# A change to a kernel

A Trainium2 kernel in Tile for eight cores. Each change is traced through the code before it is run; then its result is given, and at the end why.

## The inputs

From the reference program:

~~~python
kernel_name = 'mk_sandwich_d1_jaxref_r8_631e5f'
~~~

The reference program's inputs, by name, type and shape, before any split over the cores:

~~~text
L0_attn_x: bfloat16 [4, 512, 256]
L0_attn_Wq1: bfloat16 [256, 128]
L0_attn_Wq2: bfloat16 [128, 512]
L0_attn_Wk1: bfloat16 [256, 128]
L0_attn_Wk2: bfloat16 [128, 512]
L0_attn_Wv: bfloat16 [256, 512]
L0_attn_Wo: bfloat16 [512, 256]
L0_attn_norm_w: bfloat16 [512]
L0_ffn_W1: bfloat16 [6, 1024, 256]
L0_ffn_B1: bfloat16 [6, 1024]
L0_ffn_W2: bfloat16 [6, 256, 1024]
L0_ffn_B2: bfloat16 [6, 256]
L0_ffn_LN_G: bfloat16 [5, 256]
L0_ffn_LN_B: bfloat16 [5, 256]
~~~

## The kernel

This version passes the check below.

~~~python
import numpy as np
import concourse.bass as bass
from concourse import mybir
from concourse.masks import make_identity
AF = mybir.ActivationFunctionType
ALU = mybir.AluOpType
BF = mybir.dt.bfloat16
F32 = mybir.dt.float32
CORES = ("core_a", "core_b", "hbm")
HALO = 96
NT = HALO + 256
D = 256
NB = 6
def input_shard_spec():
    return {
        "L0_attn_x": (("core_a", "core_b"), None, None),
        "L0_ffn_W1": (None, CORES, None),
        "L0_ffn_W2": (None, None, CORES),
        "L0_ffn_B1": (None, CORES),
    }
PW = 514
def kernel(tc, ins, outs):
    nc = tc.nc
    groups = [list(range(8))]
    x = ins["L0_attn_x"]
    out = outs[0]
    mask_src = nc.inline_tensor(
        np.concatenate([np.zeros((128, 1)), np.ones((128, 1))]).astype(np.float32), name="halo_mask")
    with (
        tc.sbuf_pool(name="const", bufs=1) as cp,
        tc.sbuf_pool(name="work", bufs=2) as wp,
        tc.psum_pool(name="ps", bufs=2) as pp,
    ):
        def ph(name="h"):
            return pp.tile([128, 2, 512], F32, tag="h", name=name)
        def py(name="y"):
            return pp.tile([128, 512], F32, tag="y", name=name)
        def pt(dtype=F32, name="t"):
            return pp.tile([128, 512 if dtype == F32 else 1024], dtype, tag="t", name=name)
        half = nc.sync.partition_id() % 2
        x_sb = cp.tile([128, 2, D], BF, name="x_sb")
        x_h = cp.tile([128, D], BF, name="x_h")
        mask = cp.tile([128, 1], F32, name="mask")
        w1s = cp.tile([128, NB, D], BF, name="w1s")
        w2s = cp.tile([128, 2, NB, 128], BF, name="w2s")
        wk1 = cp.tile([128, 2, 128], BF, name="wk1")
        wq1 = cp.tile([128, 2, 128], BF, name="wq1")
        wk2 = cp.tile([128, 512], BF, name="wk2")
        wq2 = cp.tile([128, 512], BF, name="wq2")
        wv = cp.tile([128, 2, 512], BF, name="wv")
        wo = cp.tile([128, 4, D], BF, name="wo")
        prm = cp.tile([32, 128], BF, name="prm")
        bbc = cp.tile([128, 5 * D], BF, name="bbc")
        brow = cp.tile([128, NB * D], BF, name="brow")
        nc.vector.memset(prm[:], 0.0)
        nc.vector.memset(brow[:].bitcast(F32), 0.0)
        nc.sync.dma_start(out=x_sb[:], in_=x[0, bass.ds(half * 256, 256), :].rearrange("(t p) d -> p t d", p=128))
        nc.sync.dma_start(out=x_h[0:HALO, :], in_=x[0, bass.ds(half * (256 - HALO), HALO), :])
        nc.sync.dma_start(out=mask[:], in_=mask_src[bass.ds(half * 128, 128), :])
        nc.scalar.dma_start(out=wk1[:], in_=ins["L0_attn_Wk1"].rearrange("(c p) m -> p c m", p=128))
        nc.scalar.dma_start(out=wk2[:], in_=ins["L0_attn_Wk2"][:, :])
        nc.scalar.dma_start(out=prm[6:16, :], in_=ins["L0_ffn_LN_G"].rearrange("n (r p) -> (n r) p", p=128))
        nc.scalar.dma_start(out=prm[16:20, :], in_=ins["L0_attn_norm_w"].rearrange("(r p) -> r p", p=128))
        nc.scalar.dma_start(out=prm[0:6, :], in_=ins["L0_ffn_B1"][:, :])
        nc.sync.dma_start(out=wv[:], in_=ins["L0_attn_Wv"].rearrange("(c p) m -> p c m", p=128))
        nc.sync.dma_start(out=wq1[:], in_=ins["L0_attn_Wq1"].rearrange("(c p) m -> p c m", p=128))
        nc.sync.dma_start(out=wq2[:], in_=ins["L0_attn_Wq2"][:, :])
        nc.sync.dma_start(out=w1s[:], in_=ins["L0_ffn_W1"].rearrange("n h d -> h n d"))
        for c in range(2):
            nc.sync.dma_start(out=w2s[:, c], in_=ins["L0_ffn_W2"][:, c * 128:(c + 1) * 128, :].rearrange("n d h -> d n h"))
        nc.sync.dma_start(out=bbc[:], in_=ins["L0_ffn_LN_B"].rearrange("(o n) d -> o (n d)", o=1).partition_broadcast(128))
        nc.sync.dma_start(out=brow[0:1, :], in_=ins["L0_ffn_B2"].rearrange("(o n) d -> o (n d)", o=1))
        nc.sync.dma_start(out=brow[1:2, D:], in_=ins["L0_ffn_LN_B"].rearrange("(o n) d -> o (n d)", o=1))
        nc.sync.dma_start(out=wo[:], in_=ins["L0_attn_Wo"].rearrange("(c p) m -> p c m", p=128))
        ident = cp.tile([128, 128], BF, name="ident")
        make_identity(nc, ident[:])
        nhalf = cp.tile([128, 1], F32, name="nhalf")
        nc.gpsimd.memset(nhalf[:], -0.5)
        quarter = cp.tile([128, 1], F32, name="quarter")
        nc.gpsimd.memset(quarter[:], 0.25)
        hlf = cp.tile([128, 1], F32, name="hlf")
        nc.gpsimd.memset(hlf[:], 0.5)
        ones2 = cp.tile([128, 128], BF, name="ones2")
        nc.gpsimd.memset(ones2[:], 0.0)
        nc.gpsimd.memset(ones2[0:2, :], 1.0)
        warm = cp.tile([128, 1], F32, name="warm")
        nc.scalar.activation(warm[:], hlf[:], AF.Silu)
        stats = []
        for k in range(4):
            st = cp.tile([128, 9], F32, name=f"st{k}")
            nc.gpsimd.memset(st[:, 6:8], 0.0)
            nc.gpsimd.memset(st[:, 8:9], 256 * 1e-5)
            stats.append(st)
        scount = [0]
        def rpow(v, rows=128):
            r = wp.tile([128, 1], F32, name="rstd", bufs=4)
            nc.gpsimd.tensor_tensor(r[0:rows], v, nhalf[0:rows], op=ALU.pow)
            return r
        def stats_of(src, rows=128, eps=True):
            st = stats[scount[0] % 4]
            scount[0] += 1
            mv = wp.tile([128, 2], F32, name="mv", bufs=4)
            nc.vector.bn_stats(st[0:rows, 0:6], src)
            nc.vector.bn_aggr(mv[0:rows], st[0:rows, 0:9 if eps else 6])
            return mv
        def normed(src, rows=128, msk=None):
            mv = stats_of(src, rows)
            r = rpow(mv[0:rows, 1:2], rows)
            xc = wp.tile([128, D], BF, name="xc", bufs=3)
            nc.vector.tensor_scalar(xc[0:rows], src, mv[0:rows, 0:1], None, op0=ALU.subtract)
            xn = wp.tile([128, D], BF, name="xn", bufs=3)
            if msk is None:
                nc.vector.tensor_scalar(xn[0:rows], xc[0:rows], r[0:rows], None, op0=ALU.mult)
            else:
                nc.vector.tensor_scalar(xn[0:rows], xc[0:rows], r[0:rows], msk, op0=ALU.mult, op1=ALU.mult)
            return xn
        def transposed(xn, rows=128):
            p = pt(BF, name="xTp")
            for c in range(2):
                nc.tensor.transpose(p[:, c * 128:c * 128 + rows], xn[0:rows, c * 128:(c + 1) * 128], ident[0:rows, 0:rows])
            return p
        xnT = cp.tile([128, 2, NT], BF, name="xnT")
        tiles = [(x_sb[:, 0], 128, HALO, None), (x_sb[:, 1], 128, HALO + 128, None), (x_h, HALO, 0, mask)]
        for j, (src, rows, col, msk) in enumerate(tiles):
            xn = normed(src[0:rows, :], rows, None if msk is None else msk[0:rows])
            p = transposed(xn, rows)
            nc.scalar.copy(xnT[:, :, col:col + rows], p[:, 0:256].rearrange("p (c t) -> p c t", c=2)[:, :, 0:rows])
        k1T = cp.tile([128, NT], BF, name="k1T")
        q1T = cp.tile([128, 256], BF, name="q1T")
        p = py(name="k1p")
        for c in range(2):
            nc.tensor.matmul(p[:, 0:NT], wk1[:, c], xnT[:, c, :], start=c == 0, stop=c == 1)
        nc.vector.tensor_copy(k1T[:], p[:, 0:NT])
        p = py(name="q1p")
        for c in range(2):
            nc.tensor.matmul(p[:, 0:256], wq1[:, c], xnT[:, c, HALO:NT], start=c == 0, stop=c == 1)
        nc.vector.tensor_copy(q1T[:], p[:, 0:256])
        pc = cp.tile([128, 32], F32, name="pc")
        gd = cp.tile([128, 10, 128], BF, name="gd")
        negw = cp.tile([128, 4], F32, name="negw")
        wos = cp.tile([128, 4, D], BF, name="wos")
        def params():
            p = pt(BF, name="pT")
            nc.tensor.transpose(p[:, 0:32], prm[:], ident[0:32, 0:32])
            nc.vector.tensor_copy(pc[:], p[:, 0:32])
            nc.vector.tensor_scalar(negw[:], pc[:, 16:20], -0.5, None, op0=ALU.mult)
        mineT = cp.tile([128, NB, PW], BF, name="mineT")
        pieces = [(0, 1), (1, 1), (2, 2), (4, 2)]
        every = [cp.tile([128, 8, n * PW], BF, name=f"every{i}") for i, n in pieces]
        def w_of(i):
            for (s, n), e in zip(pieces, every):
                if s <= i < s + n:
                    return e[:, :, (i - s) * PW:(i - s + 1) * PW]
        def prep(i):
            p = pt(BF, name="wT")
            for c in range(2):
                nc.tensor.transpose(p[:, c * 128:(c + 1) * 128], w1s[:, i, c * 128:(c + 1) * 128], ident[:])
            for c in range(2):
                nc.tensor.transpose(p[:, 256 + c * 128:256 + (c + 1) * 128], w2s[:, c, i, :], ident[:])
            bias = mineT[:, i, 512:514].bitcast(F32)
            if i == 0:
                nc.scalar.copy(mineT[:, i, 0:512], p[:, 0:512])
                nc.vector.tensor_copy(bias, pc[:, 0:1])
            else:
                nc.scalar.copy(mineT[:, i, 256:512], p[:, 256:512])
                for c in range(2):
                    g = pc[:, 4 + i * 2 + c:5 + i * 2 + c]
                    nc.vector.tensor_scalar(mineT[:, i, c * 128:(c + 1) * 128], p[:, c * 128:(c + 1) * 128], g, None, op0=ALU.mult)
                junk = wp.tile([128, D], BF, name="junkb")
                nc.vector.tensor_tensor_reduce(junk[:], w1s[:, i, :], bbc[:, (i - 1) * D:i * D], op0=ALU.mult, op1=ALU.add,
                                               scale=1.0, scalar=pc[:, i:i + 1], accum_out=bias)
                for c in range(2):
                    g = pc[:, 4 + i * 2 + c:5 + i * 2 + c]
                    nc.vector.tensor_scalar(gd[:, (i - 1) * 2 + c], ident[:], g, None, op0=ALU.mult)
        def send(cc, k):
            s, n = pieces[k]
            cc.remote_dma_broadcast_einops(
                every[k][:].bitcast(F32), mineT[:, s:s + n, :].rearrange("p n f -> p (n f)").bitcast(F32), remote_sem=cc.sems[k],
                repeat="R p f -> S p R f")
        oT = cp.tile([128, 4, 256], BF, name="oT")
        def att_c(c):
            cs = slice(c * 128, (c + 1) * 128)
            kv_ps = ph(name="kvp")
            nc.tensor.matmul(kv_ps[:, 0, 0:NT], wk2[:, cs], k1T[:], start=True, stop=True)
            for e in range(2):
                nc.tensor.matmul(kv_ps[:, 1, 0:NT], wv[:, e, cs], xnT[:, e, :], start=e == 0, stop=e == 1)
            q_ps = py(name="qp")
            nc.tensor.matmul(q_ps[:, 0:256], wq2[:, cs], q1T[:], start=True, stop=True)
            f = wp.tile([128, NT], F32, name="f")
            f2 = wp.tile([128, NT], F32, name="f2")
            a = wp.tile([128, NT], F32, name="a")
            kv = wp.tile([128, NT], F32, name="kv")
            h = wp.tile([128, NT], BF, name="hscan")
            q = wp.tile([128, 256], BF, name="q")
            nc.scalar.activation(f[:], kv_ps[:, 0, 0:NT], AF.Tanh, scale=0.5)
            nc.scalar.activation(f2[:], f[:], AF.Tanh, scale=0.25, bias=quarter[:])
            if c % 2:
                nc.vector.tensor_scalar(a[:], f2[:], 0.5, 0.5, op0=ALU.mult, op1=ALU.add)
            else:
                nc.scalar.activation(a[:], f2[:], AF.Identity, scale=0.5, bias=hlf[:])
            nc.scalar.activation(q[:], q_ps[:, 0:256], AF.Silu)
            nc.vector.scalar_tensor_tensor(kv[:], f2[:], 1.0, kv_ps[:, 1, 0:NT], op0=ALU.subtract, op1=ALU.mult)
            nc.vector.tensor_tensor_scan(h[:], a[:], kv[:], 0.0, op0=ALU.mult, op1=ALU.add)
            eng = nc.vector if c == 3 else nc.gpsimd
            eng.tensor_tensor(oT[:, c, :], q[:], h[:, HALO:NT], op=ALU.mult)
        with tc.collective(replica_groups=groups, shared_outs=[e[:] for e in every], sems=4) as cc:
            params()
            prep(0)
            send(cc, 0)
            prep(1)
            send(cc, 1)
            for c in range(4):
                att_c(c)
            prep(2)
            prep(3)
            send(cc, 2)
            prep(4)
            prep(5)
            send(cc, 3)
            for k in range(4):
                cc.wait_inc(cc.sems[k], 16, acquire=[every[k][:]])
        for c in range(4):
            nc.vector.tensor_scalar(wos[:, c], wo[:, c], negw[:, c:c + 1], None, op0=ALU.mult)
        x1 = [None, None]
        xT = [None, None]
        def to_xT(j, xn):
            p = transposed(xn)
            t = wp.tile([128, 2, 128], BF, name="xT", bufs=4)
            nc.vector.tensor_copy(t[:].rearrange("p c t -> p (c t)"), p[:, 0:256])
            xT[j] = t
        def attn_out(j):
            js = slice(j * 128, (j + 1) * 128)
            p = py(name="att")
            for c in range(4):
                nc.tensor.matmul(p[:, 0:256], oT[:, c, js], wos[:, c], start=c == 0, stop=c == 3)
            g = pt(name="gram")
            for c in range(4):
                nc.tensor.matmul(g[:, 0:128], oT[:, c, js], oT[:, c, js], start=c == 0, stop=c == 3)
            mv = stats_of(p[:, 0:256], eps=False)
            junk = wp.tile([128, 128], F32, name="junk")
            ms = wp.tile([128, 1], F32, name="ms")
            nc.vector.tensor_tensor_reduce(junk[:], g[:, 0:128], ident[:], op0=ALU.mult, op1=ALU.add,
                                           scale=1.0, scalar=2048e-6, accum_out=ms[:])
            v2 = wp.tile([128, 1], F32, name="v2")
            nc.vector.scalar_tensor_tensor(v2[:], ms[:], 1e-5 / 2048, mv[:, 1:2], op0=ALU.mult, op1=ALU.add)
            r = rpow(v2[:])
            z = wp.tile([128, D], F32, name="z")
            nc.vector.tensor_scalar(z[:], p[:, 0:256], mv[:, 0:1], None, op0=ALU.subtract)
            xo = cp.tile([128, D], F32, name=f"x1_{j}")
            nc.vector.scalar_tensor_tensor(xo[:], z[:], r[:], x_sb[:, j], op0=ALU.mult, op1=ALU.add)
            x1[j] = xo
            return normed(xo[:])
        o_mine = cp.tile([128, 2, D], BF, name="o_mine")
        o_all = [cp.tile([128, 8, D], BF, name=f"o_all{j}") for j in range(2)]
        def final(j, y):
            mv = stats_of(y[:, 0:256])
            r = rpow(mv[:, 1:2])
            z = wp.tile([128, D], F32, name="z")
            nc.vector.tensor_scalar(z[:], y[:, 0:256], mv[:, 0:1], None, op0=ALU.subtract)
            nc.vector.scalar_tensor_tensor(o_mine[:, j], z[:], r[:], x1[j][:], op0=ALU.mult, op1=ALU.add)
        xn0 = attn_out(0)
        to_xT(0, xn0)
        pend = attn_out(1)
        E = mybir.EngineType
        with tc.manual_schedule(engines={E.PE, E.Activation, E.DVE}):
            for s in range(2 * NB):
                i, j = s // 2, s % 2
                w = w_of(i)
                hp = ph(name="hp")
                hv = hp[:].rearrange("p b (c t) -> p (b c) t", c=4)
                t = xT[j]
                hT = wp.tile([128, 8, 128], BF, name="hT")
                for r in range(8):
                    for c in range(2):
                        nc.tensor.matmul(hv[:, r], w[:, r, c * 128:(c + 1) * 128], t[:, c], start=c == 0, stop=c == 1)
                for r in range(8):
                    nc.scalar.activation(hT[:, r], hv[:, r], AF.Gelu, bias=w[:, r, 512:514].bitcast(F32))
                y = py(name="yf")
                nc.tensor.matmul(y[:, 0:256], ones2[:], brow[:, i * D:(i + 1) * D], start=True, stop=False)
                for c in range(2):
                    nc.tensor.matmul(y[:, c * 128:(c + 1) * 128], t[:, c], ident[:] if i == 0 else gd[:, (i - 1) * 2 + c],
                                     start=False, stop=False)
                for r in range(8):
                    nc.tensor.matmul(y[:, 0:256], hT[:, r], w[:, r, 256:512], start=False, stop=r == 7)
                    if r == 4 and pend is not None:
                        to_xT(1 - j, pend)
                        pend = None
                if i < NB - 1:
                    pend = normed(y[:, 0:256])
                else:
                    final(j, y)
        with tc.collective(replica_groups=groups, shared_outs=[o[:] for o in o_all], sems=2) as cc:
            for j in range(2):
                cc.remote_dma_broadcast_einops(o_all[j][:], o_mine[:, j], remote_sem=cc.sems[j], repeat="R p f -> S p R f")
            for j in range(2):
                cc.wait_inc(cc.sems[j], 16, acquire=[o_all[j][:]])
        ov = out.rearrange("b (h t p) d -> t p (b h) d", t=2, p=128)
        for j in range(2):
            nc.sync.dma_start(out=ov[j], in_=o_all[j][:])
~~~

## The check

Each version is built for the chip and then run in the instruction-level simulator with its race detector on. The run must end, and the outputs must be finite and agree with the reference within bounds. A version can fail by a data race, a semaphore race, a deadlock, NaN or inf, wrong values, a read of memory that it has not written, or a refusal by the build. The simulator fills memory that was never written with NaN and refuses most reads of bytes that still belong to an earlier tile. Tile gives a tile its slot at its first write; tiles of one tag take their slots in the order in which the code first writes them, while other ready work may be reordered; a deadlock over slots is found when the kernel is built. The race detector takes semaphore waits and drains, with what follows from them, as order. Queue order serves between TensorE's matmuls and transposes, except in the row-tile case below; on another engine it does not order a compute instruction's write after an earlier compute instruction's read, whatever the distance. It also counts as data races, when nothing orders them, two engines on one PSUM bank and 32-partition quadrant, reads included; two matmuls from different row tiles of one tiling mode into one bank and quadrant; and two Pool instructions in which different Q7 cores both read or both write the same 16 partitions, the cores being counted from each operand's start partition. A wait on an engine's compute instruction covers its earlier compute instructions. Most reads of SBUF or PSUM bytes last written under another tensor's name are refused, padding included.

## Change 1, to the kernel above

~~~diff
--- before.py
+++ after.py
@@ -18,7 +18,8 @@
         "L0_ffn_W2": (None, None, CORES),
         "L0_ffn_B1": (None, CORES),
     }
-PW = 514
+PW = 512
+SH = 0.5
 def kernel(tc, ins, outs):
     nc = tc.nc
     groups = [list(range(8))]
@@ -50,41 +51,50 @@
         wv = cp.tile([128, 2, 512], BF, name="wv")
         wo = cp.tile([128, 4, D], BF, name="wo")
         prm = cp.tile([32, 128], BF, name="prm")
+        gbc = cp.tile([128, 5 * D], BF, name="gbc")
         bbc = cp.tile([128, 5 * D], BF, name="bbc")
         brow = cp.tile([128, NB * D], BF, name="brow")
         nc.vector.memset(prm[:], 0.0)
-        nc.vector.memset(brow[:].bitcast(F32), 0.0)
+        nc.gpsimd.memset(brow[:].bitcast(F32), 0.0)
+        nc.gpsimd.memset(brow[64:65, 0:D], 1.0)
         nc.sync.dma_start(out=x_sb[:], in_=x[0, bass.ds(half * 256, 256), :].rearrange("(t p) d -> p t d", p=128))
         nc.sync.dma_start(out=x_h[0:HALO, :], in_=x[0, bass.ds(half * (256 - HALO), HALO), :])
         nc.sync.dma_start(out=mask[:], in_=mask_src[bass.ds(half * 128, 128), :])
         nc.scalar.dma_start(out=wk1[:], in_=ins["L0_attn_Wk1"].rearrange("(c p) m -> p c m", p=128))
         nc.scalar.dma_start(out=wk2[:], in_=ins["L0_attn_Wk2"][:, :])
+        nc.scalar.dma_start(out=wq1[:], in_=ins["L0_attn_Wq1"].rearrange("(c p) m -> p c m", p=128))
+        nc.scalar.dma_start(out=wq2[:], in_=ins["L0_attn_Wq2"][:, :])
+        nc.scalar.dma_start(out=prm[0:6, :], in_=ins["L0_ffn_B1"][:, :])
         nc.scalar.dma_start(out=prm[6:16, :], in_=ins["L0_ffn_LN_G"].rearrange("n (r p) -> (n r) p", p=128))
         nc.scalar.dma_start(out=prm[16:20, :], in_=ins["L0_attn_norm_w"].rearrange("(r p) -> r p", p=128))
-        nc.scalar.dma_start(out=prm[0:6, :], in_=ins["L0_ffn_B1"][:, :])
         nc.sync.dma_start(out=wv[:], in_=ins["L0_attn_Wv"].rearrange("(c p) m -> p c m", p=128))
-        nc.sync.dma_start(out=wq1[:], in_=ins["L0_attn_Wq1"].rearrange("(c p) m -> p c m", p=128))
-        nc.sync.dma_start(out=wq2[:], in_=ins["L0_attn_Wq2"][:, :])
         nc.sync.dma_start(out=w1s[:], in_=ins["L0_ffn_W1"].rearrange("n h d -> h n d"))
         for c in range(2):
             nc.sync.dma_start(out=w2s[:, c], in_=ins["L0_ffn_W2"][:, c * 128:(c + 1) * 128, :].rearrange("n d h -> d n h"))
-        nc.sync.dma_start(out=bbc[:], in_=ins["L0_ffn_LN_B"].rearrange("(o n) d -> o (n d)", o=1).partition_broadcast(128))
+        lnb, lng = ins["L0_ffn_LN_B"].rearrange("(o n) d -> o (n d)", o=1), ins["L0_ffn_LN_G"].rearrange("(o n) d -> o (n d)", o=1)
+        nc.sync.dma_start(out=gbc[:], in_=lng.partition_broadcast(128))
+        nc.sync.dma_start(out=bbc[:], in_=lnb.partition_broadcast(128))
+        nc.sync.dma_start(out=wo[:], in_=ins["L0_attn_Wo"].rearrange("(c p) m -> p c m", p=128))
         nc.sync.dma_start(out=brow[0:1, :], in_=ins["L0_ffn_B2"].rearrange("(o n) d -> o (n d)", o=1))
-        nc.sync.dma_start(out=brow[1:2, D:], in_=ins["L0_ffn_LN_B"].rearrange("(o n) d -> o (n d)", o=1))
-        nc.sync.dma_start(out=wo[:], in_=ins["L0_attn_Wo"].rearrange("(c p) m -> p c m", p=128))
+        nc.sync.dma_start(out=brow[32:33, D:], in_=lnb)
+        nc.sync.dma_start(out=brow[64:65, D:], in_=lng)
         ident = cp.tile([128, 128], BF, name="ident")
         make_identity(nc, ident[:])
-        nhalf = cp.tile([128, 1], F32, name="nhalf")
+        nhalf = cp.tile([128, 3], F32, name="nhalf")
         nc.gpsimd.memset(nhalf[:], -0.5)
         quarter = cp.tile([128, 1], F32, name="quarter")
         nc.gpsimd.memset(quarter[:], 0.25)
         hlf = cp.tile([128, 1], F32, name="hlf")
         nc.gpsimd.memset(hlf[:], 0.5)
+        mv3 = cp.tile([128, 3, 2], F32, name="mv3")
+        nc.gpsimd.memset(mv3[:], 1.0)
+        bmg = cp.tile([128, NB, D], BF, name="bmg")
+        nc.gpsimd.memset(bmg[:, 0, :], -1.0)
         ones2 = cp.tile([128, 128], BF, name="ones2")
         nc.gpsimd.memset(ones2[:], 0.0)
-        nc.gpsimd.memset(ones2[0:2, :], 1.0)
-        warm = cp.tile([128, 1], F32, name="warm")
-        nc.scalar.activation(warm[:], hlf[:], AF.Silu)
+        nc.gpsimd.memset(ones2[0:1, :], 1.0)
+        nc.gpsimd.memset(ones2[32:33, :], 1.0)
+        nc.gpsimd.memset(ones2[64:65, :], -SH)
         stats = []
         for k in range(4):
             st = cp.tile([128, 9], F32, name=f"st{k}")
@@ -92,50 +102,33 @@
             nc.gpsimd.memset(st[:, 8:9], 256 * 1e-5)
             stats.append(st)
         scount = [0]
-        def rpow(v, rows=128):
+        def rpow(v):
             r = wp.tile([128, 1], F32, name="rstd", bufs=4)
-            nc.gpsimd.tensor_tensor(r[0:rows], v, nhalf[0:rows], op=ALU.pow)
+            nc.gpsimd.tensor_tensor(r[:], v, nhalf[:, 0:1], op=ALU.pow)
             return r
-        def stats_of(src, rows=128, eps=True):
+        def stats_of(src, rows=128, eps=True, mv=None):
             st = stats[scount[0] % 4]
             scount[0] += 1
-            mv = wp.tile([128, 2], F32, name="mv", bufs=4)
+            if mv is None:
+                mv = wp.tile([128, 2], F32, name="mv", bufs=4)[:]
             nc.vector.bn_stats(st[0:rows, 0:6], src)
             nc.vector.bn_aggr(mv[0:rows], st[0:rows, 0:9 if eps else 6])
             return mv
-        def normed(src, rows=128, msk=None):
-            mv = stats_of(src, rows)
-            r = rpow(mv[0:rows, 1:2], rows)
+        def normed(src):
+            mv = stats_of(src)
+            r = rpow(mv[:, 1:2])
             xc = wp.tile([128, D], BF, name="xc", bufs=3)
-            nc.vector.tensor_scalar(xc[0:rows], src, mv[0:rows, 0:1], None, op0=ALU.subtract)
+            nc.vector.tensor_scalar(xc[:], src, mv[:, 0:1], None, op0=ALU.subtract)
             xn = wp.tile([128, D], BF, name="xn", bufs=3)
-            if msk is None:
-                nc.vector.tensor_scalar(xn[0:rows], xc[0:rows], r[0:rows], None, op0=ALU.mult)
-            else:
-                nc.vector.tensor_scalar(xn[0:rows], xc[0:rows], r[0:rows], msk, op0=ALU.mult, op1=ALU.mult)
+            nc.vector.tensor_scalar(xn[:], xc[:], r[:], SH, op0=ALU.mult, op1=ALU.add)
             return xn
         def transposed(xn, rows=128):
             p = pt(BF, name="xTp")
             for c in range(2):
                 nc.tensor.transpose(p[:, c * 128:c * 128 + rows], xn[0:rows, c * 128:(c + 1) * 128], ident[0:rows, 0:rows])
             return p
-        xnT = cp.tile([128, 2, NT], BF, name="xnT")
-        tiles = [(x_sb[:, 0], 128, HALO, None), (x_sb[:, 1], 128, HALO + 128, None), (x_h, HALO, 0, mask)]
-        for j, (src, rows, col, msk) in enumerate(tiles):
-            xn = normed(src[0:rows, :], rows, None if msk is None else msk[0:rows])
-            p = transposed(xn, rows)
-            nc.scalar.copy(xnT[:, :, col:col + rows], p[:, 0:256].rearrange("p (c t) -> p c t", c=2)[:, :, 0:rows])
-        k1T = cp.tile([128, NT], BF, name="k1T")
-        q1T = cp.tile([128, 256], BF, name="q1T")
-        p = py(name="k1p")
-        for c in range(2):
-            nc.tensor.matmul(p[:, 0:NT], wk1[:, c], xnT[:, c, :], start=c == 0, stop=c == 1)
-        nc.vector.tensor_copy(k1T[:], p[:, 0:NT])
-        p = py(name="q1p")
-        for c in range(2):
-            nc.tensor.matmul(p[:, 0:256], wq1[:, c], xnT[:, c, HALO:NT], start=c == 0, stop=c == 1)
-        nc.vector.tensor_copy(q1T[:], p[:, 0:256])
         pc = cp.tile([128, 32], F32, name="pc")
+        b1c = cp.tile([128, 6], F32, name="b1c")
         gd = cp.tile([128, 10, 128], BF, name="gd")
         negw = cp.tile([128, 4], F32, name="negw")
         wos = cp.tile([128, 4, D], BF, name="wos")
@@ -144,41 +137,73 @@
             nc.tensor.transpose(p[:, 0:32], prm[:], ident[0:32, 0:32])
             nc.vector.tensor_copy(pc[:], p[:, 0:32])
             nc.vector.tensor_scalar(negw[:], pc[:, 16:20], -0.5, None, op0=ALU.mult)
+            nc.vector.tensor_scalar(b1c[:], pc[:, 0:6], 1.0 / (SH * 256), None, op0=ALU.mult)
         mineT = cp.tile([128, NB, PW], BF, name="mineT")
         pieces = [(0, 1), (1, 1), (2, 2), (4, 2)]
         every = [cp.tile([128, 8, n * PW], BF, name=f"every{i}") for i, n in pieces]
+        wg = cp.tile([128, NB - 1, D], BF, name="wg")
+        wn = cp.tile([128, NB, D], BF, name="wn")
+        cadd = cp.tile([128, NB], F32, name="cadd")
         def w_of(i):
             for (s, n), e in zip(pieces, every):
                 if s <= i < s + n:
                     return e[:, :, (i - s) * PW:(i - s + 1) * PW]
-        def prep(i):
+        def gain_bias(lo, hi):
+            sl = slice((lo - 1) * D, (hi - 1) * D)
+            nc.vector.scalar_tensor_tensor(bmg[:, lo:hi, :].rearrange("p n d -> p (n d)"), bbc[:, sl], 1.0 / SH, gbc[:, sl],
+                                           op0=ALU.mult, op1=ALU.subtract)
+        def gain(i):
+            nc.gpsimd.tensor_tensor(wg[:, i - 1, :], w1s[:, i, :], gbc[:, (i - 1) * D:i * D], op=ALU.mult)
+        def fold(i):
+            junk = wp.tile([128, D], BF, name="junkb")
+            nc.vector.tensor_tensor_reduce(junk[:], w1s[:, i, :], bmg[:, i, :], op0=ALU.mult, op1=ALU.add,
+                                           scale=1.0 / 256, scalar=b1c[:, i:i + 1], accum_out=cadd[:, i:i + 1])
+            nc.vector.tensor_scalar(wn[:, i, :], w1s[:, 0, :] if i == 0 else wg[:, i - 1, :], cadd[:, i:i + 1], None, op0=ALU.add)
+        def turn(i, cp_eng=None):
             p = pt(BF, name="wT")
             for c in range(2):
-                nc.tensor.transpose(p[:, c * 128:(c + 1) * 128], w1s[:, i, c * 128:(c + 1) * 128], ident[:])
+                nc.tensor.transpose(p[:, c * 128:(c + 1) * 128], wn[:, i, c * 128:(c + 1) * 128], ident[:])
             for c in range(2):
                 nc.tensor.transpose(p[:, 256 + c * 128:256 + (c + 1) * 128], w2s[:, c, i, :], ident[:])
-            bias = mineT[:, i, 512:514].bitcast(F32)
-            if i == 0:
-                nc.scalar.copy(mineT[:, i, 0:512], p[:, 0:512])
-                nc.vector.tensor_copy(bias, pc[:, 0:1])
-            else:
-                nc.scalar.copy(mineT[:, i, 256:512], p[:, 256:512])
-                for c in range(2):
-                    g = pc[:, 4 + i * 2 + c:5 + i * 2 + c]
-                    nc.vector.tensor_scalar(mineT[:, i, c * 128:(c + 1) * 128], p[:, c * 128:(c + 1) * 128], g, None, op0=ALU.mult)
-                junk = wp.tile([128, D], BF, name="junkb")
-                nc.vector.tensor_tensor_reduce(junk[:], w1s[:, i, :], bbc[:, (i - 1) * D:i * D], op0=ALU.mult, op1=ALU.add,
-                                               scale=1.0, scalar=pc[:, i:i + 1], accum_out=bias)
-                for c in range(2):
-                    g = pc[:, 4 + i * 2 + c:5 + i * 2 + c]
-                    nc.vector.tensor_scalar(gd[:, (i - 1) * 2 + c], ident[:], g, None, op0=ALU.mult)
+            (cp_eng or nc.scalar.copy)(mineT[:, i, :], p[:, 0:512])
+        def gains(i):
+            for c in range(2):
+                g = pc[:, 4 + i * 2 + c:5 + i * 2 + c]
+                nc.scalar.mul(gd[:, (i - 1) * 2 + c], ident[:], g)
         def send(cc, k):
             s, n = pieces[k]
             cc.remote_dma_broadcast_einops(
-                every[k][:].bitcast(F32), mineT[:, s:s + n, :].rearrange("p n f -> p (n f)").bitcast(F32), remote_sem=cc.sems[k],
+                every[k][:], mineT[:, s:s + n, :].rearrange("p n f -> p (n f)"), remote_sem=cc.sems[k],
                 repeat="R p f -> S p R f")
+        xnT = cp.tile([128, 2, NT], BF, name="xnT")
+        k1T = cp.tile([128, NT], BF, name="k1T")
+        q1T = cp.tile([128, 256], BF, name="q1T")
+        def prelude():
+            warm = cp.tile([128, 1], F32, name="warm")
+            nc.scalar.activation(warm[:], hlf[:], AF.Silu)
+            tiles = [(x_sb[:, 0], 128, HALO), (x_sb[:, 1], 128, HALO + 128), (x_h, HALO, 0)]
+            for j, (src, rows, col) in enumerate(tiles):
+                stats_of(src[0:rows, :], rows, mv=mv3[:, j])
+            r3 = cp.tile([128, 3], F32, name="r3")
+            nc.gpsimd.tensor_tensor(r3[:], mv3[:, :, 1], nhalf[:], op=ALU.pow)
+            nc.vector.tensor_tensor(r3[0:HALO, 2:3], r3[0:HALO, 2:3], mask[0:HALO], op=ALU.mult)
+            for j, (src, rows, col) in enumerate(tiles):
+                xn = wp.tile([128, D], BF, name="xn0", bufs=3)
+                nc.vector.tensor_scalar(xn[0:rows], src[0:rows, :], mv3[0:rows, j, 0:1], r3[0:rows, j:j + 1],
+                                        op0=ALU.subtract, op1=ALU.mult)
+                p = transposed(xn, rows)
+                (nc.vector.tensor_copy if j == 1 else nc.scalar.copy)(
+                    xnT[:, :, col:col + rows], p[:, 0:256].rearrange("p (c t) -> p c t", c=2)[:, :, 0:rows])
+            p = py(name="k1p")
+            for c in range(2):
+                nc.tensor.matmul(p[:, 0:NT], wk1[:, c], xnT[:, c, :], start=c == 0, stop=c == 1)
+            nc.scalar.copy(k1T[:], p[:, 0:NT])
+            p = py(name="q1p")
+            for c in range(2):
+                nc.tensor.matmul(p[:, 0:256], wq1[:, c], xnT[:, c, HALO:NT], start=c == 0, stop=c == 1)
+            nc.vector.tensor_copy(q1T[:], p[:, 0:256])
         oT = cp.tile([128, 4, 256], BF, name="oT")
-        def att_c(c):
+        def att_mm(c):
             cs = slice(c * 128, (c + 1) * 128)
             kv_ps = ph(name="kvp")
             nc.tensor.matmul(kv_ps[:, 0, 0:NT], wk2[:, cs], k1T[:], start=True, stop=True)
@@ -186,6 +211,8 @@
                 nc.tensor.matmul(kv_ps[:, 1, 0:NT], wv[:, e, cs], xnT[:, e, :], start=e == 0, stop=e == 1)
             q_ps = py(name="qp")
             nc.tensor.matmul(q_ps[:, 0:256], wq2[:, cs], q1T[:], start=True, stop=True)
+            return kv_ps, q_ps
+        def att_c(c, kv_ps, q_ps):
             f = wp.tile([128, NT], F32, name="f")
             f2 = wp.tile([128, NT], F32, name="f2")
             a = wp.tile([128, NT], F32, name="a")
@@ -201,26 +228,8 @@
             nc.scalar.activation(q[:], q_ps[:, 0:256], AF.Silu)
             nc.vector.scalar_tensor_tensor(kv[:], f2[:], 1.0, kv_ps[:, 1, 0:NT], op0=ALU.subtract, op1=ALU.mult)
             nc.vector.tensor_tensor_scan(h[:], a[:], kv[:], 0.0, op0=ALU.mult, op1=ALU.add)
-            eng = nc.vector if c == 3 else nc.gpsimd
+            eng = nc.vector if c % 2 else nc.gpsimd
             eng.tensor_tensor(oT[:, c, :], q[:], h[:, HALO:NT], op=ALU.mult)
-        with tc.collective(replica_groups=groups, shared_outs=[e[:] for e in every], sems=4) as cc:
-            params()
-            prep(0)
-            send(cc, 0)
-            prep(1)
-            send(cc, 1)
-            for c in range(4):
-                att_c(c)
-            prep(2)
-            prep(3)
-            send(cc, 2)
-            prep(4)
-            prep(5)
-            send(cc, 3)
-            for k in range(4):
-                cc.wait_inc(cc.sems[k], 16, acquire=[every[k][:]])
-        for c in range(4):
-            nc.vector.tensor_scalar(wos[:, c], wo[:, c], negw[:, c:c + 1], None, op0=ALU.mult)
         x1 = [None, None]
         xT = [None, None]
         def to_xT(j, xn):
@@ -228,28 +237,37 @@
             t = wp.tile([128, 2, 128], BF, name="xT", bufs=4)
             nc.vector.tensor_copy(t[:].rearrange("p c t -> p (c t)"), p[:, 0:256])
             xT[j] = t
-        def attn_out(j):
+        def attn_mm(j):
             js = slice(j * 128, (j + 1) * 128)
+            g = pt(name="gram")
+            for c in range(4):
+                nc.tensor.matmul(g[:, 0:128], oT[:, c, js], oT[:, c, js], start=c == 0, stop=c == 3)
             p = py(name="att")
             for c in range(4):
                 nc.tensor.matmul(p[:, 0:256], oT[:, c, js], wos[:, c], start=c == 0, stop=c == 3)
-            g = pt(name="gram")
-            for c in range(4):
-                nc.tensor.matmul(g[:, 0:128], oT[:, c, js], oT[:, c, js], start=c == 0, stop=c == 3)
-            mv = stats_of(p[:, 0:256], eps=False)
-            junk = wp.tile([128, 128], F32, name="junk")
-            ms = wp.tile([128, 1], F32, name="ms")
-            nc.vector.tensor_tensor_reduce(junk[:], g[:, 0:128], ident[:], op0=ALU.mult, op1=ALU.add,
-                                           scale=1.0, scalar=2048e-6, accum_out=ms[:])
-            v2 = wp.tile([128, 1], F32, name="v2")
-            nc.vector.scalar_tensor_tensor(v2[:], ms[:], 1e-5 / 2048, mv[:, 1:2], op0=ALU.mult, op1=ALU.add)
-            r = rpow(v2[:])
-            z = wp.tile([128, D], F32, name="z")
-            nc.vector.tensor_scalar(z[:], p[:, 0:256], mv[:, 0:1], None, op0=ALU.subtract)
-            xo = cp.tile([128, D], F32, name=f"x1_{j}")
-            nc.vector.scalar_tensor_tensor(xo[:], z[:], r[:], x_sb[:, j], op0=ALU.mult, op1=ALU.add)
-            x1[j] = xo
-            return normed(xo[:])
+            return g, p
+        def attn_out(gps):
+            z, mvs, rs, xns = [], [], [], []
+            for g, p in gps:
+                junk = wp.tile([128, 128], F32, name="junk")
+                ms = wp.tile([128, 1], F32, name="ms")
+                nc.vector.tensor_tensor_reduce(junk[:], g[:, 0:128], ident[:], op0=ALU.mult, op1=ALU.add,
+                                               scale=1.0, scalar=2048e-6, accum_out=ms[:])
+                mv = stats_of(p[:, 0:256], eps=False)
+                v2 = wp.tile([128, 1], F32, name="v2")
+                nc.vector.scalar_tensor_tensor(v2[:], ms[:], 1e-5 / 2048, mv[:, 1:2], op0=ALU.mult, op1=ALU.add)
+                rs.append(rpow(v2[:]))
+                mvs.append(mv)
+            for j, (g, p) in enumerate(gps):
+                zt = wp.tile([128, D], F32, name="z")
+                nc.vector.tensor_scalar(zt[:], p[:, 0:256], mvs[j][:, 0:1], None, op0=ALU.subtract)
+                xo = cp.tile([128, D], F32, name=f"x1_{j}")
+                nc.vector.scalar_tensor_tensor(xo[:], zt[:], rs[j][:], x_sb[:, j], op0=ALU.mult, op1=ALU.add)
+                x1[j] = xo
+                xns.append(normed(xo[:]))
+                if j == 0:
+                    to_xT(0, xns[0])
+            return xns[1]
         o_mine = cp.tile([128, 2, D], BF, name="o_mine")
         o_all = [cp.tile([128, 8, D], BF, name=f"o_all{j}") for j in range(2)]
         def final(j, y):
@@ -258,11 +276,55 @@
             z = wp.tile([128, D], F32, name="z")
             nc.vector.tensor_scalar(z[:], y[:, 0:256], mv[:, 0:1], None, op0=ALU.subtract)
             nc.vector.scalar_tensor_tensor(o_mine[:, j], z[:], r[:], x1[j][:], op0=ALU.mult, op1=ALU.add)
-        xn0 = attn_out(0)
-        to_xT(0, xn0)
-        pend = attn_out(1)
+        warm2 = cp.tile([128, 1], F32, name="warm2")
         E = mybir.EngineType
-        with tc.manual_schedule(engines={E.PE, E.Activation, E.DVE}):
+        ENG = {E.PE, E.Activation, E.DVE}
+        with tc.collective(replica_groups=groups, shared_outs=[e[:] for e in every], sems=4) as cc:
+            with tc.manual_schedule(engines=ENG):
+                prelude()
+                m0 = att_mm(0)
+                params()
+                m1 = att_mm(1)
+                fold(0)
+                turn(0)
+                att_c(0, *m0)
+                m2 = att_mm(2)
+                gain(1)
+                att_c(1, *m1)
+                m3 = att_mm(3)
+                gain_bias(1, 2)
+                fold(1)
+                turn(1)
+                gain(2)
+                gain(3)
+                att_c(2, *m2)
+                gain_bias(2, 4)
+                for c in range(2):
+                    nc.vector.tensor_scalar(wos[:, c], wo[:, c], negw[:, c:c + 1], None, op0=ALU.mult)
+                att_c(3, *m3)
+                for c in range(2, 4):
+                    nc.vector.tensor_scalar(wos[:, c], wo[:, c], negw[:, c:c + 1], None, op0=ALU.mult)
+                nc.scalar.activation(warm2[:], hlf[:], AF.Gelu)
+                gps = [attn_mm(0), attn_mm(1)]
+                pend = attn_out(gps)
+                fold(2)
+                fold(3)
+                turn(2)
+                turn(3)
+                gains(1)
+                gains(2)
+                gain_bias(4, 6)
+                fold(4)
+                fold(5)
+                turn(4)
+                turn(5)
+                for i in range(3, 6):
+                    gains(i)
+            for k in range(4):
+                send(cc, k)
+            for k in range(4):
+                cc.wait_inc(cc.sems[k], 16, acquire=[every[k][:]])
+        with tc.manual_schedule(engines=ENG):
             for s in range(2 * NB):
                 i, j = s // 2, s % 2
                 w = w_of(i)
@@ -273,8 +335,8 @@
                 for r in range(8):
                     for c in range(2):
                         nc.tensor.matmul(hv[:, r], w[:, r, c * 128:(c + 1) * 128], t[:, c], start=c == 0, stop=c == 1)
-                for r in range(8):
-                    nc.scalar.activation(hT[:, r], hv[:, r], AF.Gelu, bias=w[:, r, 512:514].bitcast(F32))
+                for r in range(0, 8, 2):
+                    nc.scalar.activation(hT[:, r:r + 2], hv[:, r:r + 2], AF.Gelu)
                 y = py(name="yf")
                 nc.tensor.matmul(y[:, 0:256], ones2[:], brow[:, i * D:(i + 1) * D], start=True, stop=False)
                 for c in range(2):
~~~

### Trace

1. Hunks in order.
- `PW` 514→512 and `SH = 0.5`: row width of `mineT` and `every`.
- Loads: new `gbc`; Pool memsets of `brow` and of `brow[64:65, 0:D]`; LN_B moves to row 32 and LN_G to row 64.
- Constants: `nhalf` [128,3], `mv3`, `bmg`, and `ones2` rows 0, 32, 64.
- `rpow`, `stats_of`, `normed`: the last adds `SH`.
- `prep` is split into `gain_bias`, `gain`, `fold`, `turn`, `gains`; `send` loses its bitcast.
- `prelude`, `att_mm`, `attn_mm`, `attn_out` are rearranged in a `manual_schedule` inside the first collective; the sends follow it.
- Main loop: Gelu takes two r at a time, without bias.

2. `PW`. Columns 512:514 held the bias. Remaining readers are `w[:, r, c * 128:...]` and `w[:, r, 256:512]`, both below 512. `turn` writes `mineT[:, i, :]`, 512 wide, from `p[:, 0:512]`; the four transposes fill 0:256 and 256:512. Piece 2 sends 1024 columns from `mineT[:, 2:4]` into `every[2]` [128,8,1024]. The plain bf16 form is also what the `o_mine` broadcast uses. Shapes agree.

3. Is the folded bias right? Layer i wants sum(W·g·xn) + sum(W·b) + B1. The moving operand is now xn+0.5 and the weight is W·g+cadd. The product is sum(Wg·xn) + cadd·sum(xn) + 0.5·sum(Wg) + 128·cadd. With sum(xn) near 0, cadd must be (sum(Wb)+B1)/128 − sum(Wg)/256. `bmg` is b/0.5 − g, `scale=1.0 / 256`, and `b1c` is B1/128: identical. For i=0, `bmg[:, 0, :]` is −1 and `w1s[:, 0, :]` is the base: B1/128 − sum(W)/256, as needed.

4. Residual. `t` times `ident` or `gd` adds xn+0.5, or g(xn+0.5). `ones2` row 64 is −0.5 and meets 1.0 at i=0 or g after; 0.5·g is exact in bf16, so the shift cancels. Row 0 adds B2 and row 32 adds LN_B for i≥1; row 32 columns 0:D stay zero from the memset. Does bf16 rounding of xn+0.5 and of `wn` hurt? Each adds rounding of the size already present in a bf16 kernel; the bounds are not printed, so a small doubt remains.

5. First writes. `bmg[:, 0]` comes from Pool, slices 1, 2:4 and 4:6 from `gain_bias` before `fold(1)`, `fold(2)` and `fold(4)`. `wg` slices 0, 1, 2 are written by `gain(1..3)`. `wn` for i=4 reads `wg[:, 3, :]`. Which line writes slices 3 and 4? The printed calls are `gain(1)`, then `gain(2)`, `gain(3)`; the definition handles one i.

6. Following that up: `gain(i)` writes only `wg[:, i - 1, :]`, and `wg` has NB−1=5 slices. After `gain_bias(4, 6)` come `fold(4)`, `fold(5)`. In the diff's last block, between `gain_bias(2, 4)` and `fold(4)`, no `gain(4)` or `gain(5)` appears. `fold` itself does not call `gain`, nor does `gain_bias`. No other writer of `wg` exists. So `fold(4)` executes `nc.vector.tensor_scalar(wn[:, 4, :], wg[:, 3, :], cadd[:, 4:5], ...)` on 512 bytes per partition that nothing wrote, and `fold(5)` does the same on `wg[:, 4, :]`. The simulator fills those with NaN or finds them unwritten. This is certain on every schedule.

7. Prelude. `mv3` is memset to 1.0, so `r3` over 128 rows is defined although j=2 writes 96 rows. `nhalf` is [128,3], matching `mv3[:, :, 1]`. The mask multiply covers `r3[0:HALO, 2:3]`. Transposes write c·128 to c·128+rows, and the copy reads that same range.

8. Slots under the fixed order. Tag `h`: kvp0, kvp1, then kvp2 after `att_c(0)`, kvp3 after `att_c(1)`; both readers stand earlier in the text. Tag `y`: k1p, q1p, qp0..qp3, att0, att1; att0 needs qp2, read in `att_c(2)`. Tag `t`: xTp×3, pT, wT0, wT1, gram0, gram1, then xTp of `to_xT(0)`, which follows both gram reductions. No cycle appears. Banks: 4+2+2=8.

9. Pool memsets. `brow[64:65]` starts at partition 64, so core 0 serves it, while core 4 zeroed that partition in the full memset; `ones2` rows 32 and 64 are alike. The Trainium skill's GPSIMD page says consecutive Pool instructions do not hold Q7 cores together. Within one tile the write-after-write dependency is tracked by Tile, which generates the semaphores. Against neighbouring memsets of other tiles, such as the `ident` setup or `st`, no byte is shared, and no printed line orders them; a race there is possible rather than settled.

10. Main loop. `hv[:, r:r + 2]` for r=0,2,4,6 is 256 contiguous fp32; r=2 ends at column 512 of bank 0 and r=4 begins bank 1, so no instruction crosses. `hT[:, r:r + 2]` has the same shape. `pend` and `xT[0]` carry over from the first region.

11. Weighing. The Pool core pairing of step 9 is a possible race only. The unwritten `wg[:, 3:5]` of steps 5 and 6 is certain: `fold(4)` has no producer for its main input. The expected first failure is a read of never-written memory at `fold(4)`; it may be refused at build or met in simulation, and the cause is the same. If only the NaN fill were noticed, it would surface as NaN in `wn`.

Verdict before the run: it reads memory that it has not written, or goes out of bounds (chance of passing: 4 in 100).

### Result

The version read memory that it had not written, or went out of bounds.

~~~text
concourse.bass_interp.WorkerFailure: Worker process crashed during simulation: 1 (exit code 1), 2 (exit code 1), 4 (exit code 1), 6 (exit code 1), 8 (exit code 1)
Worker 1 raised RuntimeError: Attempt to read data for sbuf tensor wg_185 (id: 42) accessed memory that's uninitialized
(The other workers' errors are in this exception's `raised`, and on stderr.)
~~~

## Trying a fix

Step 6 of the trace found this fault: the message's `wg_185` is the tile `wg`, whose slices 3 and 4 no `gain` call fills. The repair has to write both ahead of `fold(4)` and `fold(5)`; beside `gain_bias(4, 6)` their other operand is prepared too.

~~~diff
--- before.py
+++ after.py
@@ -314,4 +314,6 @@
                 gains(1)
                 gains(2)
+                gain(4)
+                gain(5)
                 gain_bias(4, 6)
                 fold(4)
~~~

With `gain(4)` and `gain(5)`, all five slices of `wg` have a writer in front of their reader, and Tile makes the Vector reads wait for the Pool products. No tile or slot is added, and both inputs, `w1s` and `gbc`, are fully loaded. The risks left are the one-row Pool memsets that start at partitions 32 and 64, which step 9 left open, and the rounding of step 4; either may have been hidden by this fault. Chance of passing: 72 in 100.

The patched version passed the check.

The run confirms that giving slices 3 and 4 of `wg` a writer was all the check still wanted; the patched version was not run on a chip. The patch cures the fault, since `fold(4)` and `fold(5)` now read computed products, and it gives up no part of the change. Putting the two calls directly behind `gain(3)` would also put them ahead of their readers, though no run tested that place.

## Why change 1 failed

The deciding rule comes from the check: most reads of memory that the version has not written are refused, the read of `wg` here among them. Tile can order a reader behind a writer but supplies no missing writer. Before the change `prep(i)` scaled the transposed `w1s` by `pc` itself for every layer from 1 on, so no layer's scaled weights depended on a separate call for that layer.

A chip would be harmed, by the code (not run): leftover SBUF bytes would stand in for W1·g of layers 4 and 5, would be sent to all cores, and would feed the first matmuls of those layers.

The trace in hindsight. The verdict before the run was right. Steps 5 and 6 decided it; the message confirms `wg`, though `fold(4)` as the reader is only likely.

Step 9's doubt was a fair one: the check counts as a data race, when nothing orders them, two Pool instructions in which different Q7 cores both write the same 16 partitions, and that rule does not ask for a shared byte. The pass of the patched version, which keeps the memsets of `brow` and `ones2` and their neighbours, settles the doubt for the checker only.

That pass also settles for the check the small doubt of step 4 about rounding of xn+0.5 and `wn`, which rested on unprinted bounds, and bears out the slot order of step 8.

To carry over. When a per-layer routine is split into separately called producer and consumer helpers, list the index of every call and check that each slice a consumer reads has a producer call; here `gain` covered 1 to 3 while `fold` needed 1 to 5.
